# A change to a kernel

A Trainium2 kernel in Tile. Each change is traced through the code before it is run; then its result is given, and at the end why.

## The inputs

From the reference program:

~~~python
kernel_name = 'mk_sandwich_d1_jaxref_r4_06d1b7'
~~~

The reference program's inputs, by name, type and shape:

~~~text
L0_attn_x: float32 [8, 512, 256]
L0_attn_in_proj_w: float32 [1024, 256]
L0_attn_conv_w: float32 [512, 1, 4]
L0_attn_conv_b: float32 [512]
L0_attn_x_proj_w: float32 [33, 512]
L0_attn_dt_proj_w: float32 [512, 1]
L0_attn_dt_proj_b: float32 [512]
L0_attn_A_log: float32 [512, 16]
L0_attn_D: float32 [512]
L0_attn_out_proj_w: float32 [256, 512]
L0_ffn_Wq: float32 [16, 256, 64]
L0_ffn_Wk: float32 [16, 256, 64]
L0_ffn_Wv: float32 [16, 8, 256, 64]
L0_ffn_Wo: float32 [16, 8, 64, 256]
L0_ffn_Wsel_v: float32 [16, 8, 256]
L0_ffn_Wsel_o: float32 [16, 8, 256]
L0_ffn_ln1_g: float32 [256]
L0_ffn_ln1_b: float32 [256]
L0_ffn_ln2_g: float32 [256]
L0_ffn_ln2_b: float32 [256]
L0_ffn_W1: float32 [256, 1024]
L0_ffn_b1: float32 [1024]
L0_ffn_W2: float32 [1024, 256]
L0_ffn_b2: float32 [256]
~~~

## The kernel

This version passes the check below.

~~~python
import heapq
import math
from contextlib import ExitStack
import concourse.bass as bass
import concourse.tile as tile
from concourse import mybir
from concourse._compat import with_exitstack
from concourse.masks import make_identity
F32 = mybir.dt.float32
AF = mybir.ActivationFunctionType
ALU = mybir.AluOpType
AX = mybir.AxisListType
PSUM = bass.MemoryType.PSUM
P = 128
B, S, D = 8, 512, 256
ND = D // P
NT = S // P
DI, NS, KC = 512, 16, 4
NC = DI // P
NG = 2
H, HP, E, F = 16, 64, 8, 1024
NF = F // P
NROT, BASE = 32, 10000.0
EPS = 1e-5
X0 = 6.5
S0 = 0.99849881774
FAR = 1e30
LEAST = 0.5
NET, FIRST = -9, 99
NS_PER_COL = {"tensor_tensor_scan": 2.2, "reciprocal": 6.4, "bn_stats": 1.5}
MANUAL = {mybir.EngineType.PE, mybir.EngineType.DVE, mybir.EngineType.Activation, mybir.EngineType.Pool}
CW, CB, DTB, DD, AL = 0, 4, 5, 6, 7
NCH = AL + NS
class _Norm:
    def __init__(self, nc, vector, const, pool):
        self.nc, self.vector, self.pool = nc, vector, pool
        self.power = const.tile([P, NT], F32, name="minus_half")
        nc.gpsimd.memset(self.power, -0.5)
    def __call__(self, out, rows):
        nc, vector, n = self.nc, self.vector, len(rows)
        st = self.pool.tile([P, n, 6], F32, tag="ln_st", name="ln_st")
        mv = self.pool.tile([P, n, 2], F32, tag="ln_mv", name="ln_mv")
        rs = self.pool.tile([P, n], F32, tag="ln_rs", name="ln_rs")
        for i, r in enumerate(rows):
            vector.bn_stats(st[:, i, :], r)
            vector.bn_aggr(mv[:, i, :], st[:, i, :])
            yield 0.0
        vector.tensor_scalar(rs, mv[:, :, 1], EPS, None, ALU.add)
        nc.gpsimd.tensor_tensor(rs, rs, self.power[:, :n], ALU.pow)
        yield 1.5
        for i, r in enumerate(rows):
            vector.tensor_scalar(
                out[:, i, :], r, mv[:, i, 0:1], rs[:, i : i + 1], ALU.subtract, ALU.mult
            )
            yield 0.1
class _Order:
    def __init__(self):
        self.now, self.n, self.queue, self.rest = 0.0, 0, [], []
        self.here, self.vec = 0.0, 0.0
    def pe(self, us):
        self.now += us
        self.here = self.now
    def vector(self, us):
        self.vec = max(self.vec, self.here) + us
    def after(self, us, do):
        heapq.heappush(self.queue, (self.here + us, self.n, do))
        self.n += 1
    def then(self, us, do):
        heapq.heappush(self.queue, (max(self.here, self.vec) + us, self.n, do))
        self.n += 1
    def start(self, parts, rank, us=0.0):
        self.rest.append([self.here + us, rank, parts])
    def _part(self, r, at):
        self.here, vec = at, self.vec
        wait = next(r[2], None)
        if wait is None:
            self.rest.remove(r)
        else:
            r[0] = max(self.here, self.vec if self.vec > vec else 0.0) + wait
    def run(self, until=None):
        while until is None or not until():
            due = self.queue[0][0] if self.queue else self.now + FAR
            most = min(due, self.now)
            ready = [r for r in self.rest if r[0] <= most]
            if ready and self.vec < most - LEAST + 1e-6:
                r = min(ready, key=lambda r: r[1])
                self._part(r, max(r[0], self.vec))
            elif due <= self.now:
                self.here = due
                heapq.heappop(self.queue)[2]()
            else:
                self.here = self.now
                if until is None:
                    return
                times = [max(r[0], self.vec + LEAST) for r in self.rest] + [due]
                self.now = self.here = min(times)
class _Vector:
    def __init__(self, engine, order):
        self.engine, self.order = engine, order
    def __getattr__(self, name):
        def traced(*args, **kw):
            cols = max(math.prod(a.shape[1:]) for a in args if hasattr(a, "shape"))
            self.order.vector(0.1 + NS_PER_COL.get(name, 1.13) * 1e-3 * cols)
            return getattr(self.engine, name)(*args, **kw)
        return traced
@with_exitstack
def kernel_body(
    ctx: ExitStack,
    tc: tile.TileContext,
    x: bass.AP,
    m_in: bass.AP,
    m_chan: bass.AP,
    m_x: bass.AP,
    m_dt: bass.AP,
    m_out: bass.AP,
    wqk: bass.AP,
    wv: bass.AP,
    wo: bass.AP,
    wsel: bass.AP,
    w1: bass.AP,
    b1: bass.AP,
    w2: bass.AP,
    rows: bass.AP,
    rope: bass.AP,
    turn: bass.AP,
    out: bass.AP,
):
    nc = tc.nc
    const = ctx.enter_context(tc.tile_pool(name="const", bufs=1))
    small = ctx.enter_context(tc.tile_pool(name="small", bufs=3))
    ident = const.tile([P, P], F32, name="ident")
    make_identity(nc, ident)
    order_of = _Order()
    vector = _Vector(nc.vector, order_of)
    norm = _Norm(nc, vector, const, small)
    args = (x, m_in, m_chan, m_x, m_dt, m_out, wqk, wv, wo, wsel, w1, b1, w2, rows, rope, turn)
    _layers(tc, ident, order_of, vector, norm, *args, out)
def _layers(
    tc, ident, order_of, vector, norm, x, m_in, m_chan, m_x, m_dt, m_out, wqk, wv, wo, wsel, w1,
    b1, w2, rows, rope, turn, out,
):
    nc = tc.nc
    with ExitStack() as ctx:
        pool = lambda name, bufs, **kw: ctx.enter_context(tc.tile_pool(name=name, bufs=bufs, **kw))
        const = pool("const1", 1)
        wpool = pool("weights", 2)
        seq = pool("seq", 2)
        big = pool("big", 7)
        half = pool("half", 5)
        work = pool("work", 2)
        one = pool("one", 1)
        step = pool("step", 2)
        small = pool("small1", 4)
        psum = pool("psum", 3, space=PSUM)
        psum_a = pool("psum_a", 1, space=PSUM)
        x1_d = [tc.dram_tile([P, NT, D], F32, name=f"x1_d_{b}") for b in range(B)]
        go_d = [tc.dram_tile([H * E, S], F32, name=f"go_d_{b}") for b in range(B)]
        bc_d = [tc.dram_tile([2 * NS + 1, S], F32, name=f"bc_d_{b}") for b in range(B)]
        sz_d = [tc.dram_tile([NC // 2, P, 2, S], F32, name=f"sz_d_{b}") for b in range(B)]
        wqk_d = [tc.dram_tile([P, 2, ND, P], F32, name=f"wqk_d_{i}") for i in range(H // 2)]
        chan = const.tile([P, NC, NCH], F32, name="chan")
        w_x = const.tile([P, NC, 2 * NS + 1], F32, name="w_x")
        w_dt = const.tile([P, NC], F32, name="w_dt")
        decay = const.tile([P, NC, NS], F32, name="decay")
        w_sel = const.tile([P, ND, 2 * H * E], F32, name="w_sel")
        angle = const.tile([P, 2, 1, S], F32, name="angle")
        sign = const.tile([P, 1], F32, name="sign")
        b1_t = const.tile([P, NF], F32, name="b1_t")
        rows_t = const.tile([P, 4, D], F32, name="rows_t")
        g1, o1, g2, o2 = (rows_t[:, i : i + 1, :].to_broadcast([P, NT, D]) for i in range(4))
        order = const.tile([P, E], F32, name="order")
        for e in range(E):
            nc.gpsimd.memset(order[:, e : e + 1], float(E - e))
        def first_constants():
            nc.sync.dma_start(out=chan, in_=m_chan)
            nc.sync.dma_start(out=w_x, in_=m_x)
            nc.sync.dma_start(out=w_dt, in_=m_dt.rearrange("o (m p) -> p (o m)", p=P))
            nc.scalar.activation(decay, chan[:, :, AL : AL + NS], AF.Exp)
            nc.scalar.mul(decay, decay, -1.0)
        def later_constants():
            nc.sync.dma_start(out=w_sel, in_=wsel)
            nc.sync.dma_start(out=angle[:, :, 0, :], in_=rope)
            half_turn = half.tile([P, P], F32, tag="half", name="half_turn")
            nc.sync.dma_start(out=half_turn, in_=turn)
            nc.sync.dma_start(out=b1_t, in_=b1)
            nc.sync.dma_start(
                out=rows_t.rearrange("p r d -> p (r d)"),
                in_=rows[:, : 4 * D].to_broadcast([P, 4 * D]),
            )
            yield 8.0
            vector.tensor_reduce(sign, half_turn, AX.X, ALU.add)
            vector.tensor_scalar(angle[:, 1, 0, :], angle[:, 1, 0, :], sign, None, ALU.mult)
            for i in range(H // 2):
                w = wpool.tile([P, 2, ND, P], F32, tag="wqk", name=f"wqk_s_{i}")
                nc.sync.dma_start(out=w, in_=wqk[i])
                yield 6.0
                nc.scalar.mul(w[:, 0], w[:, 0], HP**-0.5)
                nc.sync.dma_start(out=wqk_d[i], in_=w)
        def banks(name):
            return psum.tile([P, 2, S], F32, tag="mm", name=name)
        def to_features(to, frm, name):
            ps = banks(f"ps_tr_{name}")
            for c in range(ND):
                for t in range(NT):
                    nc.tensor.transpose(ps[:, c, bass.ts(t, P)], frm[:, t, bass.ts(c, P)], ident)
            nc.scalar.copy(to, ps)
        das = [const.tile([P, NG, S], F32, name=f"da_{i}") for i in range(2)]
        for da in das:
            nc.gpsimd.memset(da[:, :, 0:1], 0.0)
        n = NT * 2 * H
        state = {}
        pe, after, then = order_of.pe, order_of.after, order_of.then
        def front(b):
            while b > 1 and not (b - 2 in gated and (b < 3 or b - 3 in finished)):
                yield 1.0
            xin = big.tile([P, NT, D], F32, tag="big", name=f"xin_{b}")
            nc.sync.dma_start(out=xin, in_=x[b].rearrange("(t p) d -> p t d", p=P))
            xn = big.tile([P, NT, D], F32, tag="big", name=f"xn_m_{b}")
            yield 5.0
            yield from norm(xn, [xin[:, t, :] for t in range(NT)])
            xt = one.tile([P, ND, S], F32, tag="xt_m", name=f"xt_m_{b}")
            to_features(xt, xn, f"m_{b}")
            pe(1.05)
            yield 1.2
            def project(m):
                w = wpool.tile([P, ND, 2 * P], F32, tag="w_m", name=f"w_in_{b}_{m}")
                nc.sync.dma_start(out=w, in_=m_in[:, :, m * P : (m + 2) * P])
                ps = banks(f"ps_in_{b}_{m}")
                for i in range(2):
                    for c in range(ND):
                        nc.tensor.matmul(
                            ps[:, i, :], lhsT=w[:, c, bass.ts(i, P)], rhs=xt[:, c, :],
                            start=(c == 0), stop=(c == ND - 1),
                        )
                pe(3.42)
                return ps
            raw = []
            for m in range(0, NC, 2):
                ps = project(m)
                raw.append(big.tile([P, 2, S], F32, tag="big", name=f"raw_{b}_{m}"))
                nc.scalar.copy(raw[-1], ps)
                yield 1.2
            while b == 1 and 0 not in through:
                yield 1.0
            xs = []
            for m in range(NC):
                if m % 2 == 0:
                    xs.append(big.tile([P, 2, S], F32, tag="big", name=f"xs_{b}_{m}"))
                src, to = raw[m // 2][:, m % 2, :], xs[-1][:, m % 2, :]
                tap = lambda k: chan[:, m, CW + k : CW + k + 1]
                vector.tensor_scalar(
                    to, src, tap(KC - 1), chan[:, m, CB : CB + 1], ALU.mult, ALU.add
                )
                for k in range(KC - 1):
                    yield 0.0
                    late = KC - 1 - k
                    vector.scalar_tensor_tensor(
                        to[:, late:], src[:, : S - late], tap(k), to[:, late:], ALU.mult, ALU.add
                    )
                yield 0.0
            yield 0.1
            for xc in xs:
                nc.scalar.activation(xc, xc, AF.Silu)
            yield 3.6
            px = banks(f"ps_x_{b}")
            for m in range(NC):
                nc.tensor.matmul(
                    px[: 2 * NS + 1, 0, :], lhsT=w_x[:, m, :], rhs=xs[m // 2][:, m % 2, :],
                    start=(m == 0), stop=(m == NC - 1),
                )
            pe(3.42)
            bcd = half.tile([2 * NS + 1, S], F32, tag="half", name=f"bcd_{b}")
            nc.scalar.copy(bcd, px[: 2 * NS + 1, 0, :])
            nc.sync.dma_start(out=bc_d[b], in_=bcd)
            row = half.tile([P, S], F32, tag="half", name=f"row_{b}")
            nc.sync.dma_start(
                out=row, in_=bc_d[b][2 * NS : 2 * NS + 1, :].to_broadcast([P, S])
            )
            yield 1.0
            for m in range(0, NC, 2):
                ps = project(NC + m)
                sz = big.tile([P, 2, S], F32, tag="big", name=f"sz_{b}_{m}")
                nc.scalar.activation(sz, ps, AF.Silu)
                nc.sync.dma_start(out=sz_d[b][m // 2], in_=sz)
                yield 1.5
            yield 2.0
            us, lns = [], []
            for m in range(0, NC, 2):
                u = big.tile([P, 2, S], F32, tag="big", name=f"u_{b}_{m}")
                for i in range(2):
                    nc.scalar.activation(u[:, i, :], row, AF.Abs, **step_size(m + i))
                yield 1.4
                nc.scalar.activation(u, u, AF.Exp, scale=-1.0)
                us.append(u)
                yield 1.1
            for u in us:
                m = 2 * len(lns)
                ln = big.tile([P, 2, S], F32, tag="big", name=f"ln_{b}_{m}")
                lns.append(ln)
                nc.scalar.activation(ln, u, AF.Ln, bias=1.0)
                yield 2.4
                for i in range(2):
                    w = half.tile([P, S], F32, tag="half", name=f"w_{b}_{m + i}")
                    vector.tensor_scalar(w, u[:, i, :], 1.0, 1.0, ALU.add, ALU.subtract)
                    yield 0.0
                    vector.tensor_tensor(u[:, i, :], u[:, i, :], w, ALU.subtract)
                    yield 0.0
                vector.tensor_tensor(ln, ln, u, ALU.add)
                yield 0.0
            prepared[b] = xs, lns, row
        def step_size(m):
            return dict(scale=w_dt[:, m : m + 1], bias=chan[:, m, DTB : DTB + 1])
        def mamba(b):
            while b not in prepared or (b and b - 1 not in scanned):
                yield 0.5
            xs, lns, row = prepared[b]
            dt = one.tile([P, NC, S], F32, tag="dt", name=f"dt_{b}")
            dtx = one.tile([P, NC, S], F32, tag="dtx", name=f"dtx_{b}")
            for m in range(NC):
                nc.scalar.activation(dt[:, m, :], row, AF.Relu, **step_size(m))
                if m % 2:
                    yield 1.0
            for m in range(0, NC, 2):
                two = slice(m, m + 2)
                vector.tensor_tensor(dt[:, two], dt[:, two], lns[m // 2], ALU.add)
                yield 0.0
                vector.tensor_tensor(dtx[:, two], dt[:, two], xs[m // 2], ALU.mult)
                yield 0.1
            while b and b - 1 not in through:
                yield 0.5
            xc = one.tile([P, NC, S], F32, tag="xc", name=f"xc_{b}")
            for m in range(NC):
                nc.scalar.mul(xc[:, m, :], xs[m // 2][:, m % 2, :], chan[:, m, DD : DD + 1])
            def decays(k):
                g, m = k // NC * NG, k % NC
                for j in range(NG):
                    nc.scalar.activation(
                        das[k % 2][:, j, 1:S], dt[:, m, 1:S], AF.Exp,
                        scale=decay[:, m, g + j : g + j + 1],
                    )
            def add(k, h, j):
                nc.gpsimd.dma_start(out=xc[:, k % NC, :], in_=h[:, j, :], accum_op=ALU.add)
            scanning.add(b)
            if b + 1 < B:
                order_of.start(front(b + 1), 2 * b - 1 if b else FIRST)
                order_of.start(mamba(b + 1), 2 * (b + 1))
            steps = NS // NG * NC
            decays(0)
            hs = {}
            for k in range(steps):
                g, m = k // NC * NG, k % NC
                if m == 0:
                    bt = step.tile([P, NG, S], F32, tag="bt", name=f"bt_{b}_{g}")
                    ct = step.tile([P, NG, S], F32, tag="ct", name=f"ct_{b}_{g}")
                    for to, r in ((bt, g), (ct, NS + g)):
                        nc.sync.dma_start(
                            out=to.rearrange("p n s -> p (n s)"),
                            in_=bc_d[b][r : r + NG, :].rearrange("n s -> (n s)").unsqueeze(0)
                            .to_broadcast([P, NG * S]),
                        )
                h = hs[k] = step.tile([P, NG, S], F32, tag="h", bufs=4, name=f"h_{b}_{k}")
                vector.tensor_tensor(
                    h, bt, dtx[:, m : m + 1, :].to_broadcast([P, NG, S]), ALU.mult
                )
                if k + 1 < steps:
                    decays(k + 1)
                yield 0.0
                flat = h.rearrange("p n s -> p (n s)")
                vector.tensor_tensor_scan(
                    flat, das[k % 2].rearrange("p n s -> p (n s)"), flat, 0.0, ALU.mult, ALU.add
                )
                if k:
                    add(k - 1, hs[k - 1], 0)
                if k > 1:
                    add(k - 2, hs.pop(k - 2), 1)
                yield 0.0
                vector.tensor_tensor(h, h, ct, ALU.mult)
                yield 0.0
            add(steps - 1, hs[steps - 1], 0)
            add(steps - 2, hs[steps - 2], 1)
            scanned.add(b)
            while 0 < b < B - 1 and b + 1 not in prepared:
                yield 0.5
            sz = []
            for m in range(0, NC, 2):
                sz.append(big.tile([P, 2, S], F32, tag="big", name=f"sz_1_{b}_{m}"))
                nc.sync.dma_start(out=sz[-1], in_=sz_d[b][m // 2])
            xin = big.tile([P, NT, D], F32, tag="big", name=f"xin_1_{b}")
            nc.sync.dma_start(out=xin, in_=x[b].rearrange("(t p) d -> p t d", p=P))
            yield 5.2
            add(steps - 1, hs[steps - 1], 1)
            yield 3.5
            for m in range(0, NC, 2):
                vector.tensor_tensor(xc[:, m : m + 2], xc[:, m : m + 2], sz[m // 2], ALU.mult)
                yield 0.0
            yield 0.1
            w = []
            for m in range(0, NC, 2):
                w.append(wpool.tile([P, 2, D], F32, tag="w_m", name=f"w_out_{b}_{m}"))
                nc.sync.dma_start(out=w[-1], in_=m_out[:, m : m + 2, :])
            po = banks(f"ps_out_{b}").rearrange("p a (t d) -> p (a t) d", d=D)
            for t in range(NT):
                for m in range(NC):
                    nc.tensor.matmul(
                        po[:, t, :], lhsT=xc[:, m, bass.ts(t, P)], rhs=w[m // 2][:, m % 2, :],
                        start=(m == 0), stop=(m == NC - 1),
                    )
                pe(1.71)
                if t == 1:
                    yield 0.0
            through.add(b)
            x1 = big.tile([P, NT, D], F32, tag="big", name=f"x1_{b}")
            nc.scalar.copy(x1, po)
            yield 1.2
            yield from norm(x1, [x1[:, t, :] for t in range(NT)])
            vector.tensor_tensor(x1, x1, xin, ALU.add)
            nc.sync.dma_start(out=x1_d[b], in_=x1)
            yield 0.0
            while b > 1 and b - 2 not in summed:
                yield 1.0
            xn = big.tile([P, NT, D], F32, tag="big", name=f"xn_{b}")
            yield from norm(xn, [x1[:, t, :] for t in range(NT)])
            xt = seq.tile([P, ND, S], F32, tag="xt", name=f"xt_{b}")
            to_features(xt, xn, f"g_{b}")
            pe(1.05)
            yield 1.2
            key = big.tile([P, n, E], F32, tag="big", name=f"key_{b}")
            s = big.tile([P, n, E], F32, tag="big", name=f"s_{b}")
            ps = banks(f"ps_sel_{b}")
            for t in range(NT):
                for c in range(ND):
                    nc.tensor.matmul(
                        ps[:, t // 2, bass.ts(t % 2, 2 * H * E)], lhsT=xt[:, c, bass.ts(t, P)],
                        rhs=w_sel[:, c, :], start=(c == 0), stop=(c == ND - 1),
                    )
            pe(3.42)
            yield 0.1
            flat = ps.rearrange("p a (n e) -> p (a n) e", e=E)
            vector.tensor_scalar(key, flat, X0, None, ALU.min)
            nc.scalar.activation(s, flat, AF.Exp, scale=-1.0)
            yield 2.5
            vector.tensor_scalar(s, s, 1.0, None, ALU.add)
            yield 0.0
            gv = seq.tile([P, NT, H, E], F32, tag="gv", name=f"gv_{b}")
            gt = half.tile([P, NT, H, E], F32, tag="half", name=f"gt_{b}")
            which = "p (t g h) e -> p t g h e"
            for g, to in ((0, gv), (1, gt)):
                mine = lambda tile: tile.rearrange(which, t=NT, g=2)[:, :, g]
                sg, kg = mine(s), mine(key)
                for t in range(NT):
                    vector.reciprocal(sg[:, t], sg[:, t])
                    yield 0.0
                a = half.tile([P, NT, H, E], F32, tag="half", name=f"a_{b}_{g}")
                vector.tensor_scalar(a, sg, S0, 0.0, ALU.subtract, ALU.max)
                yield 0.0
                vector.scalar_tensor_tensor(kg, a, 16.0, kg, ALU.mult, ALU.add)
                yield 0.0
                for k in range(2):
                    hit = half.tile([P, NT, H, E], F32, tag="half", name=f"hit_{b}_{g}_{k}")
                    top = small.tile([P, NT, H], F32, tag="top", bufs=1, name=f"top_{b}_{g}_{k}")
                    wide = top.unsqueeze(3).to_broadcast([P, NT, H, E])
                    vector.tensor_reduce(top, kg, AX.X, ALU.max)
                    yield 0.0
                    vector.tensor_tensor(hit, kg, wide, ALU.is_equal)
                    yield 0.0
                    vector.tensor_tensor(
                        hit, hit, order.unsqueeze(1).unsqueeze(1).to_broadcast([P, NT, H, E]),
                        ALU.mult,
                    )
                    yield 0.0
                    vector.tensor_reduce(top, hit, AX.X, ALU.max)
                    yield 0.0
                    vector.tensor_tensor(hit, hit, wide, ALU.is_equal)
                    yield 0.0
                    if k == 0:
                        vector.scalar_tensor_tensor(kg, hit, -FAR, kg, ALU.mult, ALU.add)
                        yield 0.0
                        vector.tensor_tensor(to, sg, hit, ALU.mult)
                    else:
                        vector.tensor_tensor(hit, sg, hit, ALU.mult)
                        yield 0.0
                        vector.tensor_tensor(to, to, hit, ALU.add)
                    yield 0.0
                if g == 0:
                    state[b] = xt, gv
            yield 0.1
            ps = banks(f"ps_go_{b}")
            for t in range(NT):
                nc.tensor.transpose(
                    ps[:, 0, bass.ts(t, P)], gt[:, t].rearrange("p h e -> p (h e)"), ident
                )
            pe(0.6)
            go = half.tile([P, S], F32, tag="half", name=f"go_{b}")
            nc.scalar.copy(go, ps[:, 0, :])
            nc.sync.dma_start(out=go_d[b], in_=go)
            gated.add(b)
        class Pair:
            def __init__(self, b, pair):
                self.b, self.pair, self.id = b, pair, f"{b}_{pair}"
                self.xt, self.gv = state[b]
                self.p, self.og = {}, {}
            def project(self):
                w = wpool.tile([P, 2, ND, P], F32, tag="wqk", name=f"wqk_{self.id}")
                nc.sync.dma_start(out=w, in_=wqk_d[self.pair])
                ps = banks(f"ps_qk_{self.id}")
                for i in range(2):
                    for c in range(ND):
                        nc.tensor.matmul(
                            ps[:, i, :], lhsT=w[:, i, c, :], rhs=self.xt[:, c, :],
                            start=(c == 0), stop=(c == ND - 1),
                        )
                pe(3.42)
                after(0.05, lambda: self.turned(ps))
            def turned(self, ps):
                self.sin = work.tile([P, 2, S], F32, tag="p", name=f"sin_{self.id}")
                vector.tensor_tensor(
                    self.sin, ps, angle[:, 1].to_broadcast([P, 2, S]), ALU.mult
                )
                self.qk = one.tile([P, 2, S], F32, tag="qk", name=f"qk_{self.id}")
                vector.tensor_tensor(
                    self.qk, ps, angle[:, 0].to_broadcast([P, 2, S]), ALU.mult
                )
                then(0.0, self.rotate)
            def rotate(self):
                for j in range(0, P, HP):
                    for to, frm in ((j, j + NROT // 2), (j + NROT // 2, j)):
                        nc.gpsimd.dma_start(
                            out=self.qk[to : to + NROT // 2].rearrange("p i s -> p (i s)"),
                            in_=self.sin[frm : frm + NROT // 2].rearrange("p i s -> p (i s)"),
                            accum_op=ALU.add,
                        )
            def scores(self, t):
                if t == 0:
                    self.pt = one.tile([P, 2, NT, S], F32, tag="pt", name=f"pt_{self.id}")
                ps = banks(f"ps_s_{self.id}_{t}")
                for j in range(2):
                    feats = slice(j * HP, j * HP + HP)
                    nc.tensor.matmul(
                        ps[:, j, :], lhsT=self.qk[feats, 0, bass.ts(t, P)], rhs=self.qk[feats, 1, :],
                        start=True, stop=True,
                    )
                pe(1.13)
                low = small.tile([P, 2], F32, tag="low", name=f"low_{self.id}_{t}")
                p = self.p[t] = work.tile([P, 2, S], F32, tag="p", name=f"p_{self.id}_{t}")
                total = small.tile([P, 2], F32, tag="total", name=f"total_{self.id}_{t}")
                def lowest():
                    vector.tensor_reduce(low, ps, AX.X, ALU.max, negate=True)
                    then(0.0, exponentials)
                def exponentials():
                    for j in range(2):
                        nc.scalar.activation(
                            p[:, j, :], ps[:, j, :], AF.Exp, bias=low[:, j : j + 1],
                            accum_out=total[:, j : j + 1],
                        )
                    after(2.0, scaled)
                def scaled():
                    vector.reciprocal(total, total)
                    for j in range(2):
                        nc.scalar.mul(p[:, j, :], p[:, j, :], total[:, j : j + 1])
                after(0.05, lowest)
            def turn_over(self, t):
                pp = banks(f"ps_pt_{self.id}_{t}")
                for j in range(2):
                    for i in range(NT):
                        nc.tensor.transpose(
                            pp[:, j, bass.ts(i, P)], self.p[t][:, j, bass.ts(i, P)], ident
                        )
                pe(1.05)
                after(
                    0.05,
                    lambda: nc.scalar.copy(
                        self.pt[:, :, :, bass.ts(t, P)], pp.rearrange("p j (i q) -> p j i q", q=P)
                    ),
                )
            def values(self, k):
                if k == 0:
                    self.v = one.tile([P, 2, NT, HP], F32, tag="v", name=f"v_{self.id}")
                j, t = k // 2, k % 2 * 2
                if t == 0:
                    self.wv = wpool.tile([P, ND, E * HP], F32, tag="wv", name=f"wv_{self.id}_{j}")
                    nc.sync.dma_start(out=self.wv, in_=wv[2 * self.pair + j])
                ps = banks(f"ps_v_{self.id}_{k}")
                for i in range(2):
                    for c in range(ND):
                        nc.tensor.matmul(
                            ps[:, i, :], lhsT=self.xt[:, c, bass.ts(t + i, P)],
                            rhs=self.wv[:, c, :], start=(c == 0), stop=(c == ND - 1),
                        )
                pe(3.42)
                after(0.05, lambda: self.weighted(k, ps))
            def weighted(self, k, ps):
                j, t = k // 2, k % 2 * 2
                ve = work.tile([P, 2, E, HP], F32, tag="ve", name=f"ve_{self.id}_{k}")
                gate = self.gv[:, t : t + 2, 2 * self.pair + j, :]
                vector.tensor_tensor(
                    ve, ps.rearrange("p a (e i) -> p a e i", i=HP),
                    gate.unsqueeze(3).to_broadcast([P, 2, E, HP]), ALU.mult,
                )
                nc.gpsimd.tensor_tensor(ve[:, :, 0:4], ve[:, :, 0:4], ve[:, :, 4:8], ALU.add)
                nc.gpsimd.tensor_tensor(ve[:, :, 0:2], ve[:, :, 0:2], ve[:, :, 2:4], ALU.add)
                nc.gpsimd.tensor_tensor(
                    self.v[:, j, t : t + 2, :], ve[:, :, 0], ve[:, :, 1], ALU.add
                )
            def attend(self):
                po = banks(f"ps_o_{self.id}")
                for t in range(NT):
                    for j in range(2):
                        nc.tensor.matmul(
                            po[j * HP : j * HP + HP, 0, :], lhsT=self.v[:, j, t, :],
                            rhs=self.pt[:, j, t, :], start=(t == 0), stop=(t == NT - 1),
                        )
                pe(4.4)
                self.o = one.tile([P, 1, S], F32, tag="o", name=f"o_{self.id}")
                nc.scalar.copy(self.o, po[:, 0:1, :])
                after(0.8, lambda: self.weigh(0))
                after(0.9, lambda: self.weigh(1))
            def weigh(self, q):
                gb = wpool.tile([P, 2, S], F32, tag="gb", name=f"gb_{self.id}_{q}")
                for j in range(2):
                    r = (2 * self.pair + j) * E + 2 * q
                    nc.sync.dma_start(
                        out=gb[j * HP : j * HP + HP].rearrange("p e s -> p (e s)"),
                        in_=go_d[self.b][r : r + 2, :].rearrange("e s -> (e s)")
                        .unsqueeze(0).to_broadcast([HP, 2 * S]),
                    )
                og = self.og[q] = work.tile([P, 2, S], F32, tag="og", name=f"og_{self.id}_{q}")
                vector.tensor_tensor(og, self.o.to_broadcast([P, 2, S]), gb, ALU.mult)
            def add_output(self, k):
                if self.pair == 0 and k == 0:
                    sums[self.b] = psum_a.tile([P, ND, S], F32, tag="sum", name=f"ps_a_{self.b}")
                pa, q, i = sums[self.b], k // 2, k % 2
                if i == 0:
                    w = self.wo = wpool.tile(
                        [P, 2, D], F32, tag="wo", name=f"wo_{self.id}_{q}"
                    )
                    for j in range(2):
                        nc.sync.dma_start(
                            out=w[j * HP : j * HP + HP],
                            in_=wo[2 * self.pair + j][:, q, :].rearrange("(i p) d -> p i d", i=2),
                        )
                for c in range(ND):
                    nc.tensor.matmul(
                        pa[:, c, :], lhsT=self.wo[:, i, bass.ts(c, P)], rhs=self.og[q][:, i, :],
                        start=(self.pair == 0 and k == 0),
                        stop=(self.pair == H // 2 - 1 and k == E - 1),
                    )
                pe(1.71)
                if i == 1 and q + 2 < E // 2:
                    after(0.05, lambda: self.weigh(q + 2))
        def feed_forward(b, pa):
            xt, _ = state.pop(b)
            acc = big.tile([P, ND, S], F32, tag="big", name=f"acc_{b}")
            vector.tensor_tensor(acc, xt, pa, ALU.add)
            summed.add(b)
            yield 0.1
            while b + 1 < B and not (b + 1 in gated and (b + 2 == B or b + 2 in scanning)):
                yield 1.0
            ps = banks(f"ps_acc_{b}")
            ps = ps.rearrange("p a (t d) -> p (a t) d", d=D)
            for t in range(NT):
                for c in range(ND):
                    nc.tensor.transpose(ps[:, t, bass.ts(c, P)], acc[:, c, bass.ts(t, P)], ident)
            pe(1.05)
            y = big.tile([P, NT, D], F32, tag="big", name=f"y_{b}")
            nc.scalar.copy(y, ps)
            yield 1.2
            yield from norm(y, [y[:, t, :] for t in range(NT)])
            vector.tensor_tensor(y, y, g1, ALU.mult)
            yield 0.0
            vector.tensor_tensor(y, y, o1, ALU.add)
            yield 0.1
            yt = big.tile([P, ND, S], F32, tag="big", name=f"yt_{b}")
            to_features(yt, y, f"f_{b}")
            pe(1.05)
            yield 1.2
            b2 = half.tile([P, 1, D], F32, tag="half", name=f"b2_{b}")
            nc.sync.dma_start(out=b2[:, 0, :], in_=rows[:, 4 * D :].to_broadcast([P, D]))
            vector.tensor_tensor(y, y, b2.to_broadcast([P, NT, D]), ALU.add)
            for k in range(2):
                w = big.tile([P, ND, F // 2], F32, tag="big", name=f"w1_{b}_{k}")
                nc.sync.dma_start(out=w, in_=w1[:, :, k * F // 2 : (k + 1) * F // 2])
                hid = []
                for f in range(0, NF // 2, 2):
                    ps = banks(f"ps_f1_{b}_{k}_{f}")
                    h = big.tile([P, 2, S], F32, tag="big", name=f"hid_{b}_{k}_{f}")
                    for i in range(2):
                        at = k * NF // 2 + f + i
                        for c in range(ND):
                            nc.tensor.matmul(
                                ps[:, i, :], lhsT=w[:, c, bass.ts(f + i, P)], rhs=yt[:, c, :],
                                start=(c == 0), stop=(c == ND - 1),
                            )
                        pe(1.71)
                        nc.scalar.activation(
                            h[:, i, :], ps[:, i, :], AF.Relu, bias=b1_t[:, at : at + 1]
                        )
                    hid.append(h)
                    yield 6.0
                w = big.tile([P, NF // 2, D], F32, tag="big", name=f"w2_{b}_{k}")
                nc.sync.dma_start(out=w, in_=w2[:, k * NF // 2 : (k + 1) * NF // 2, :])
                ps = banks(f"ps_f2_{b}_{k}").rearrange("p a (t d) -> p (a t) d", d=D)
                for t in range(NT):
                    for f in range(NF // 2):
                        nc.tensor.matmul(
                            ps[:, t, :], lhsT=hid[f // 2][:, f % 2, bass.ts(t, P)], rhs=w[:, f, :],
                            start=(f == 0), stop=(f == NF // 2 - 1),
                        )
                    pe(1.71)
                    if t == 1:
                        yield 0.0
                yield 0.1
                vector.tensor_tensor(y, y, ps, ALU.add)
                yield 4.0
            z = big.tile([P, NT, D], F32, tag="big", name=f"z_{b}")
            x1 = big.tile([P, NT, D], F32, tag="big", name=f"x1_f_{b}")
            nc.sync.dma_start(out=x1, in_=x1_d[b])
            yield from norm(z, [y[:, t, :] for t in range(NT)])
            vector.tensor_tensor(z, z, g2, ALU.mult)
            yield 0.0
            vector.tensor_tensor(z, z, o2, ALU.add)
            yield 0.0
            yield from norm(z, [z[:, t, :] for t in range(NT)])
            vector.tensor_tensor(z, z, x1, ALU.add)
            nc.sync.dma_start(out=out[b].rearrange("(t p) d -> p t d", p=P), in_=z)
            finished.add(b)
        sums, prepared = {}, {}
        scanning, scanned, through, gated, summed, finished = (set() for _ in range(6))
        def follow(b, pair):
            b, pair = (b, pair + 1) if pair + 1 < H // 2 else (b + 1, 0)
            if b < B:
                order_of.run(lambda: b in state)
                pairs[b, pair] = Pair(b, pair)
                pairs[b, pair].project()
        def ahead(n, following):
            for part in (
                "v0", "s0", 0, 1, "v1", "s1", 2, 3, "t0", "s2", "v2", "t1", "s3", 4, 5, "v3", "t2",
                following, 6, "t3", 7,
            ):
                if isinstance(part, int):
                    if last:
                        last.add_output(part)
                elif isinstance(part, str):
                    {"v": n.values, "s": n.scores, "t": n.turn_over}[part[0]](int(part[1]))
                else:
                    part()
                order_of.run()
        last = None
        with tc.manual_schedule(engines=MANUAL):
            first = front(0)
            order_of.start(first, 0, next(first))
            order_of.start(mamba(0), 0)
            first_constants()
            order_of.run(lambda: 0 in scanning)
            order_of.start(later_constants(), NET)
            order_of.run(lambda: 0 in state)
            pairs = {}
            follow(-1, H // 2 - 1)
            for b in range(B):
                for pair in range(H // 2):
                    now = pairs.pop((b, pair))
                    ahead(now, lambda: follow(b, pair))
                    if pair == 0 and b:
                        order_of.start(feed_forward(b - 1, sums[b - 1]), NET)
                    order_of.run(lambda: b in gated)
                    now.attend()
                    order_of.run()
                    last = now
            order_of.run(lambda: 1 in last.og)
            for k in range(E):
                last.add_output(k)
                order_of.run()
            order_of.start(feed_forward(B - 1, sums[B - 1]), NET)
            order_of.run(lambda: not (order_of.queue or order_of.rest))
def _constants(np):
    half = NROT // 2
    inv = np.float32(BASE) ** (-np.arange(half, dtype=np.float32) / np.float32(half))
    ang = inv[:, None] * np.arange(S, dtype=np.float32)[None, :]
    cos, sin = np.ones((HP, S), np.float32), np.zeros((HP, S), np.float32)
    cos[:NROT] = np.tile(np.cos(ang), (2, 1))
    sin[:NROT] = np.tile(np.sin(ang), (2, 1))
    rope = np.stack([np.tile(cos, (2, 1)), np.tile(sin, (2, 1))], 1)
    turn = np.zeros((P, P), np.float32)
    for h in range(2):
        for i in range(half):
            a, b = h * HP + i, h * HP + half + i
            turn[b, a] = -1.0
            turn[a, b] = 1.0
    return rope, turn
def _laid_out(np, v):
    v = {k: np.asarray(a) for k, a in v.items()}
    m = {k[len("L0_attn_"):]: a for k, a in v.items() if k.startswith("L0_attn_")}
    f = {k[len("L0_ffn_"):]: a for k, a in v.items() if k.startswith("L0_ffn_")}
    def blocks(a):
        return np.moveaxis(a.reshape(-1, P, *a.shape[1:]), 0, 1)
    chan = np.concatenate(
        [m["conv_w"][:, 0, :]] + [m[k][:, None] for k in ("conv_b", "dt_proj_b", "D")] + [m["A_log"]], 1
    )
    x_rows = np.concatenate([m["x_proj_w"][1:], m["x_proj_w"][:1]], 0)
    qk = np.stack([f["Wq"], f["Wk"]], 0).reshape(2, H // 2, 2, ND, P, HP)
    qk = qk.transpose(1, 4, 0, 3, 2, 5).reshape(H // 2, P, 2, ND, P)
    wv = f["Wv"].reshape(H, E, ND, P, HP).transpose(0, 3, 2, 1, 4).reshape(H, P, ND, E * HP)
    wo = f["Wo"].reshape(H, E // 2, P, D).transpose(0, 2, 1, 3)
    sel = np.stack([f["Wsel_v"], f["Wsel_o"]], 0).reshape(2 * H * E, D)
    rope, turn = _constants(np)
    return {
        "x": m["x"],
        "m_in": blocks(m["in_proj_w"].T),
        "m_chan": blocks(chan),
        "m_x": blocks(x_rows.T),
        "m_dt": m["dt_proj_w"].reshape(1, DI),
        "m_out": blocks(m["out_proj_w"].T),
        "wqk": qk,
        "wv": wv,
        "wo": wo,
        "wsel": blocks(sel.T),
        "w1": blocks(f["W1"]),
        "b1": blocks(f["b1"]),
        "w2": blocks(f["W2"]),
        "rows": np.concatenate([f[k] for k in ("ln1_g", "ln1_b", "ln2_g", "ln2_b", "b2")])[None],
        "rope": rope,
        "turn": turn,
    }
def kernel(**inputs):
    import numpy as np
    import concourse.bacc as bacc
    from concourse.bass_utils import run_bass_kernel_spmd
    nc = bacc.Bacc("TRN2", target_bir_lowering=False, num_devices=1)
    arrays, args = {}, []
    for name, a in _laid_out(np, inputs).items():
        a = np.ascontiguousarray(a)
        arrays[f"in_{name}_dram"] = a
        dt = mybir.dt.from_np(a.dtype)
        args.append(nc.dram_tensor(f"in_{name}_dram", a.shape, dt, kind="ExternalInput").ap())
    args.append(nc.dram_tensor("out_dram", (B, S, D), F32, kind="ExternalOutput").ap())
    with tile.TileContext(nc) as tc:
        kernel_body(tc, *args)
    r = run_bass_kernel_spmd(nc, [arrays], core_ids=[0])
    return r.results[0]["out_dram"]
~~~

## The check

Each version is built for the chip and then run in the instruction-level simulator with its race detector on. The run must end, and the outputs must be finite and agree with the reference within bounds. A version can fail by a data race, a semaphore race, a deadlock, NaN or inf, wrong values, a read of memory that it has not written, or a refusal by the build. The simulator fills memory that was never written with NaN and refuses most reads of bytes that still belong to an earlier tile. Tile gives a tile its slot at its first write; tiles of one tag take their slots in the order in which the code first writes them, while other ready work may be reordered; a deadlock over slots is found when the kernel is built. The race detector takes semaphore waits and drains, with what follows from them, as order. Queue order serves between TensorE's matmuls and transposes, except in the row-tile case below; on another engine it does not order a compute instruction's write after an earlier compute instruction's read, whatever the distance. It also counts as data races, when nothing orders them, two engines on one PSUM bank and 32-partition quadrant, reads included; two matmuls from different row tiles of one tiling mode into one bank and quadrant; and two Pool instructions in which different Q7 cores both read or both write the same 16 partitions, the cores being counted from each operand's start partition. A wait on an engine's compute instruction covers its earlier compute instructions. Most reads of SBUF or PSUM bytes last written under another tensor's name are refused, padding included.

## Change 1, to the kernel above

~~~diff
--- before.py
+++ after.py
@@ -26,7 +26,7 @@
 S0 = 0.99849881774
 FAR = 1e30
 LEAST = 0.5
-NET, FIRST = -9, 99
+NET, FIRST = -9, 0.2
 NS_PER_COL = {"tensor_tensor_scan": 2.2, "reciprocal": 6.4, "bn_stats": 1.5}
 MANUAL = {mybir.EngineType.PE, mybir.EngineType.DVE, mybir.EngineType.Activation, mybir.EngineType.Pool}
 CW, CB, DTB, DD, AL = 0, 4, 5, 6, 7
@@ -234,6 +234,13 @@
                         )
                 pe(3.42)
                 return ps
+            def gate():
+                for m in range(0, NC, 2):
+                    ps = project(NC + m)
+                    sz = big.tile([P, 2, S], F32, tag="big", name=f"sz_{b}_{m}")
+                    nc.scalar.activation(sz, ps, AF.Silu)
+                    nc.sync.dma_start(out=sz_d[b][m // 2], in_=sz)
+                    yield 1.5
             raw = []
             for m in range(0, NC, 2):
                 ps = project(m)
@@ -277,12 +284,8 @@
                 out=row, in_=bc_d[b][2 * NS : 2 * NS + 1, :].to_broadcast([P, S])
             )
             yield 1.0
-            for m in range(0, NC, 2):
-                ps = project(NC + m)
-                sz = big.tile([P, 2, S], F32, tag="big", name=f"sz_{b}_{m}")
-                nc.scalar.activation(sz, ps, AF.Silu)
-                nc.sync.dma_start(out=sz_d[b][m // 2], in_=sz)
-                yield 1.5
+            if b:
+                yield from gate()
             yield 2.0
             us, lns = [], []
             for m in range(0, NC, 2):
@@ -308,6 +311,9 @@
                 vector.tensor_tensor(ln, ln, u, ALU.add)
                 yield 0.0
             prepared[b] = xs, lns, row
+            if b == 0:
+                yield 9.0
+                yield from gate()
         def step_size(m):
             return dict(scale=w_dt[:, m : m + 1], bias=chan[:, m, DTB : DTB + 1])
         def mamba(b):
@@ -444,7 +450,7 @@
             gv = seq.tile([P, NT, H, E], F32, tag="gv", name=f"gv_{b}")
             gt = half.tile([P, NT, H, E], F32, tag="half", name=f"gt_{b}")
             which = "p (t g h) e -> p t g h e"
-            for g, to in ((0, gv), (1, gt)):
+            def best(g, to):
                 mine = lambda tile: tile.rearrange(which, t=NT, g=2)[:, :, g]
                 sg, kg = mine(s), mine(key)
                 for t in range(NT):
@@ -481,8 +487,11 @@
                         yield 0.0
                         vector.tensor_tensor(to, to, hit, ALU.add)
                     yield 0.0
-                if g == 0:
-                    state[b] = xt, gv
+            yield from best(0, gv)
+            state[b] = xt, gv
+            order_of.start(heads(b, best, gt), 2 * b + 0.5)
+        def heads(b, best, gt):
+            yield from best(1, gt)
             yield 0.1
             ps = banks(f"ps_go_{b}")
             for t in range(NT):
~~~

### Trace

1. The diff, hunk by hunk.
- Hunk 1: `FIRST` goes from 99 to 0.2. It is the rank of `front(1)` in `_Order`, so it alters emission order only.
- Hunk 2: new generator `gate()` holds the `sz` projection: tags `w_m`, `mm`, `big`; reads `xt` (tag `xt_m`, pool `one`, bufs 1); writes `sz_d[b]`.
- Hunk 3: the inline `sz` loop becomes `if b: yield from gate()`.
- Hunk 4: for `b == 0`, `gate()` runs after `prepared[b] = ...` and `yield 9.0`.
- Hunk 5: the loop over `g` becomes generator `best(g, to)`; tiles `a`, `hit` (`half`), `top`, `s`, `key`.
- Hunk 6: `state[b]` is set after `best(0, gv)`; the rest (`best(1, gt)`, transposes, `go`, `go_d[b]`, `gated.add(b)`) becomes generator `heads` with rank `2 * b + 0.5`.

2. Closures. `best` binds `s`, `key`, `which`, `b` of the finished `mamba(b)` frame; `heads` gets `b`, `best`, `gt` as arguments and uses `banks`, `half`, `go_d`, `gated` of `_layers`. `mine` takes `g` from the argument. `gate` uses `project` and `xt` of `front(0)`. Instructions, operands and engines are those of the old code. `heads` has yields, so it is a generator.

3. Does `gate()` of batch 0 write `sz_d[0]` before `mamba(0)` reads it? The read `nc.sync.dma_start(out=sz[-1], in_=sz_d[b][m // 2])` follows the scan loop of `steps = 16 // 2 * 4 = 32` trips, each three vector ops of 1024 columns: 1.26 + 2.35 + 1.26 = 4.87 µs, about 156 µs of model time. After `prepared[0]` at time T, `front(0)` is ready at T + 9.0. It has rank 0, as `mamba(0)`; `min(ready, key=...)` takes the first in `rest`, and `front(0)` was started first. So both `gate` parts are emitted from near T + 9 on, within a few µs of each other, far before the read. Traced write then read on a `tc.dram_tile` gives Tile the dependency.

4. The slot of `xt_m`. `xt_m_1` is first written by `to_features(xt, xn, f"m_{b}")`: PE transposes, then `nc.scalar.copy(to, ps)`. With one slot, that copy needs `xt_m_0` released, which needs the `gate()` matmuls of batch 0. Under `tc.manual_schedule(engines=MANUAL)` the printed lines suggest emission order per engine. If the transposes and copy of batch 1 were emitted before the last gate matmuls, is there a cycle? The order is run by hand.

5. Timeline from T (last vector op of `front(0)` ends; the final `yield 0.0` sets r[0] = T, and the next part sets `prepared[0]`, uses no vector, ready at about T + 9).
- `mamba(0)` polls at 0.5 steps: resumes by T + 0.5; two Relu parts with `yield 1.0` each: T + 2.5.
- Four vector ops of 1.26 with waits 0, 0.1, 0, 0.1: about T + 7.7.
- That part sets `scanning.add(0)`, starts `front(1)` with rank 0.2 at about T + 7.7, and emits the first `h` product (vec ≈ T + 9.0). `run(lambda: 0 in scanning)` returns and `later_constants` starts with rank -9.
- `front(1)` cannot run until `self.vec < most - LEAST`; then the lowest rank among ready wins. `mamba(0)` has r[0] = vec after each part, so whenever the vector gate opens at vec + 0.5 it is ready, rank 0 < 0.2. Its parts always advance vec by at least 1.26, closing the gate again at that `now`.
- So through the scan `front(1)` loses every contest, as it did with 99: `self.now` advances only to vec + 0.5, where `mamba(0)` is chosen, unless `pe()` pushes `now` ahead. `gate` pushes `now` by 3.42 twice; the backlog is taken by rank again, `mamba(0)` first with `here = max(r[0], vec)`, and each part leaves it ready at vec < most.
- Both gate parts of `front(0)` (rank 0, first in list) therefore precede any part of `front(1)`, which needs `yield 5.0` and a norm before `to_features`. The gate matmuls come first on PE, and their `Silu` comes before the copy on ScalarE. No cycle over `xt_m`.

6. The `big` tag, 7 slots, during `gate()` of batch 0. Live at T + 9: `xs_0_0`, `xs_0_2` (last read by `nc.scalar.mul(xc...)`, emitted at T + 7.7), `lns` (last read before that). `u` tiles are done. `sz_0_0`, `sz_0_2` are freed by their DMA. All earlier readers are already emitted, so slots come free.

7. Where `FIRST` matters: after the scan of batch 0, `mamba(0)` waits at `yield 5.2`, `yield 3.5`, and `front(1)` and `mamba(1)` (rank 2) run there. `front(1)` against `mamba(0)` has the same ranking as before; against `mamba(1)`, which only polls until `1 in prepared`, the difference is negligible. The real change comes from `heads(0)`, rank 0.5: `front(1)` now beats it. Before, the `g == 1` selection ran at rank 0 ahead of `front(1)`.

8. `big` count in that window. After `best(0, gv)` of batch 0, `key_0` and `s_0` stay live until `heads(0)` emits `best(1, gt)`. `front(1)` holds `raw_1_0`, `raw_1_2` (made in the gaps). Its vector convolution yields 0.0, so it now runs first: `xs_1_0`, `xs_1_2`: 6 live. The `raw` readers are then all emitted: 4 live. At `yield 0.1`, `yield 3.6` `heads(0)` runs; its length is 4 reciprocals of 128 columns (0.92 each) and about 15 ops of 0.68: near 14 µs. `front(1)` interleaves: `sz_1_*` transient, freed by DMA; `u_1_0`, `u_1_2`: 6 with `key`, `s`; `ln_1_0`: 7. `ln_1_2` comes after the last read of `u_1_0`, so the count stays 7 even if `heads(0)` is not finished. Gaps before it: 3.6 + 3.42 + 1.0 + 2×(3.42 + 1.5) + 2.0 + 2×2.5 + 2.4 exceed 27 µs, and `u_1_0` is done by then. `heads(0)` fits, shared with Pair vector work. The count holds.

9. `half` tag, 5 slots, same window. `gt_0`, `a_0_1`, `hit_0_1_k`, `bcd_1`, `row_1`: 5. `a` is dead after one use and `bcd` after its DMA. `row_0` was last read by the Relu. `go_0` and `w_1_*` then find slots. `half_turn` is freed early.

10. Batches b ≥ 1. `heads(b)` has rank 2b + 0.5, formerly 2b. Competitors: `front(b + 1)` rank 2b − 1 (ahead in both versions), `mamba(b + 1)` rank 2b + 2 and `front(b + 2)` rank 2b + 1 (behind in both), NET ahead in both. The order among them is unchanged; the only shift is one merged part at the hand-over. `weigh` reads `go_d[b]` only after `order_of.run(lambda: b in gated)`, which `heads` still sets after the DMA. The last `run` waits for `rest` to empty.

11. PSUM and neighbours. `gate` uses `banks` tiles written by PE and read by one ScalarE activation, as before. The Trainium skill, "PSUM — Partial Sum Buffer", makes two engines on one bank and quadrant an error; the pair `vector.tensor_scalar(key, flat...)` and `nc.scalar.activation(s, flat...)` is untouched, and no new pair appears.

12. Weighing. No fault is certain. The riskiest new access is the late read of `xt_m_0` by `gate()` against the single-slot write of `xt_m_1`; the tie `min(ready, key=lambda r: r[1])` with `front(0)` at rank 0 against `FIRST` 0.2 closes it. Next is slot pressure on `big` and `half` while `heads(0)` yields to `front(1)`, which rests on estimated model times; a deadlock at build remains possible. The forecast is a pass.

Verdict before the run: it passes the check (chance of passing: 66 in 100).

### Result

The version read memory that it had not written, or went out of bounds.

~~~text
RuntimeError: Attempt to read data for sbuf tensor pt_0_0_853 (id: 146) accessed memory that's partially uninitialized
~~~

## Trying a fix

`pt_0_0` is batch 0, pair 0; part of it is unwritten when read. Its only reader is `attend`, which needs all four copies queued by `turn_over`. Each is due 0.05 after its transposes. For "t0" to "t2" a later `pe` carries `now` past that. After "t3" comes only part 7, which does nothing while `last` is None, so `order_of.run()` can leave the last copy queued. `order_of.run(lambda: b in gated)` then returns without draining the queue if `heads(0)` has finished, and `attend` reads columns 384 to 511 first. The likely trigger is the new ranking: `front(1)` at `FIRST` 0.2 adds its `pe` time while `heads(0)` runs. Later pairs have part 7's 1.71. The repair must make `attend` wait for the copies themselves; the ranks may stay.

~~~diff
--- before.py
+++ after.py
@@ -508,5 +508,5 @@
                 self.b, self.pair, self.id = b, pair, f"{b}_{pair}"
                 self.xt, self.gv = state[b]
-                self.p, self.og = {}, {}
+                self.p, self.og, self.over = {}, {}, set()
             def project(self):
                 w = wpool.tile([P, 2, ND, P], F32, tag="wqk", name=f"wqk_{self.id}")
@@ -576,10 +576,10 @@
                         )
                 pe(1.05)
-                after(
-                    0.05,
-                    lambda: nc.scalar.copy(
+                def copied():
+                    nc.scalar.copy(
                         self.pt[:, :, :, bass.ts(t, P)], pp.rearrange("p j (i q) -> p j i q", q=P)
-                    ),
-                )
+                    )
+                    self.over.add(t)
+                after(0.05, copied)
             def values(self, k):
                 if k == 0:
@@ -771,5 +771,5 @@
                     if pair == 0 and b:
                         order_of.start(feed_forward(b - 1, sums[b - 1]), NET)
-                    order_of.run(lambda: b in gated)
+                    order_of.run(lambda: b in gated and len(now.over) == NT)
                     now.attend()
                     order_of.run()
~~~

Each copy now records its `t`, and `attend` is emitted only when all `NT` are recorded, whether or not `gated` came first. The wait can end, because the pending copy is in the queue and `run` moves `now` to its due time. Pairs with a `last` already meet the condition, so their order stays. No tile or slot is added. A slot deadlock or wrong order elsewhere under the new ranking could still show, but the build had already passed. Chance of passing: 83 in 100.

The patched version passed the check.

The run confirms the cause and the cure: with `attend` held until all four copies are emitted, the version passes, and no second fault shows. It was not run on a chip. The likely part of `front(1)` was not tested alone. The patch gives up nothing of the change: later pairs already meet the new condition. The order of `scaled` before `turn_over(t)` still rests on the clock alone, though it held here.

## Why change 1 failed

Tile derives its waits from the accesses traced so far, so a read traced before its write gets no wait on it. The unguarded read also stands in the passing kernel, where only timing protected it. After `state[0]`, vector work of about 30 µs of model time (14.5 for the gate selection, 15.5 for the `Pair` callbacks) exceeds 29.24 µs of `pe()` time, so batch 0 was likely not yet gated and the wait popped the copy. A chip would be harmed too, since the matmuls would read stale SBUF for queries 384 to 511.

The trace in hindsight. Apart from `weigh` in step 10, no step followed the callbacks of `Pair` or the parts of `ahead`; step 8 named `Pair` only for its vector work. Step 1 said that `FIRST` "alters emission order only", and the trace tested that order only for pool slots and the DRAM tiles. It took for granted that the `after` callbacks are emitted before their readers.

Step 10 quoted `order_of.run(lambda: b in gated)` and checked it only for `go_d[b]`; it did not ask what else had to be emitted by then. Step 7 saw that `front(1)` now beats `heads(0)`, but did not follow its `pe()` calls into the clock that `ahead` shares. Step 8 added three of those 3.42, but only as room for `heads(0)` to finish.

Step 8's "about 15 ops of 0.68" are 16, which gives about 14.5 rather than 14. Step 10's "one merged part" is one part split in two: setting `state[b]` and the first reciprocal of the second selection were one part before. The slot deadlock held possible in step 12 did not occur: the change built and failed only when it was run, and the patch touches no rank and no pool. The late read of `xt_m_0`, which step 12 put first among the risks, caused no fault; the deferred copy into `pt_0_0` was not on its list.

To carry over. When a change alters ranks or waits in a kernel that emits instructions from a timed callback queue, list every deferred write and find the line that forces it to be emitted before its reader. Check the first trip in particular, where skipped parts do not advance the clock.
